# A change to a kernel

A Trainium2 kernel in raw Bass. Each change is traced through the code before it is run; then its result is given, and at the end why.

## The inputs

From the reference program:

~~~python
kernel_name = 'mk_seq_preln_d1_jaxref_r8_59ac3a'
~~~

The reference program's inputs, by name, type and shape:

~~~text
L0_attn_x: float32 [4, 1024, 128]
L0_attn_mask: bool [4, 256]
L0_attn_W_qk: float32 [128, 1024]
L0_attn_W_v: float32 [128, 128]
L0_attn_W_out: float32 [128, 128]
L0_attn_b_out: float32 [128]
L0_attn_conv: float32 [8, 21]
L0_ffn_ew: float32 [6, 3]
L0_ffn_act_w: float32 [6]
L0_ffn_We: float32 [20, 128, 128]
L0_ffn_be: float32 [20, 128]
L0_ffn_Wq: float32 [6, 128, 128]
L0_ffn_Wk: float32 [6, 128, 128]
L0_ffn_Wv: float32 [6, 128, 128]
L0_ffn_Wo: float32 [6, 128, 128]
L0_ffn_ln_g: float32 [128]
L0_ffn_ln_b: float32 [128]
~~~

## The kernel

This version passes the check below. Parts that the changes do not touch are left out, as marked.

~~~python
from collections import namedtuple
from contextlib import ExitStack
import numpy as np
import concourse.bass as bass
from concourse import mybir
F32 = mybir.dt.float32
F32R = mybir.dt.float32r
BF16 = mybir.dt.bfloat16
ACT = mybir.ActivationFunctionType
ALU = mybir.AluOpType
AX = mybir.AxisListType
P = 128
BATCH, TOK, DIM = 4, 1024, 128
HEADS, QUAD, DV = 8, 4, 16
SLOT = 32
CHUNK = 512
NCHUNK = TOK // CHUNK
KB = TOK // P
BPC = CHUNK // P
DQK = 64
MAXPOS = 10
# ... lines 22 to 26 left out
EPS_G = 1e-6
NE = 512
EXT_ROWS = 6
HALF_STEPS = NCHUNK * KB
PIECES = QUAD * KB
ENTRIES = 3 * QUAD
NODES = 6
UNITS = NODES * BATCH
SCALE_B = DV ** -0.5
TERMS = ((0, 0), (0, 1), (1, 0))
MROW_B = DV * len(TERMS)
KROWS_B = MROW_B + 2
# ... lines 39 to 44 stand in the diff
MROWS_B = 4 * D16
BLOCKS = 2 * PIECES
def edges():
    at, out = 0, []
# ... lines 49 to 53 left out
def side(kb, qc):
    r = kb - BPC * qc
# ... lines 56 to 65 left out
    s, lo, hi, at = side(kb, qc)
# ... lines 67 to 69 left out
        lo, at = lo + DQK, at + DQK
    return s, lo, hi, at
def chain(eng, sem, base):
    n = [0]
    def link(ins):
        n[0] += 1
        ins.then_inc(sem, 1)
        eng.wait_ge(sem, base + n[0])
    return link
def program(nc, x, w_qk, w_v, w_out, b_out, conv, conv_rev, ew, act_w, We, be, Wq, Wk, Wv, Wo, ln_g, ln_b,
# ... lines 80 to 82 left out
    x1d = dram("x1d", [BATCH * NCHUNK, P, BPC, DIM])
    node = dram("node", [UNITS + BATCH, P, TOK])
    ext = dram("ext", [EXT_ROWS, HEADS, NE])
    wpd = dram("wpd", [NODES, P, WP_COLS])
    wvd = dram("wvd", [NODES, P, P])
    wfd = dram("wfd", [NODES, P, WF_COLS])
    partd = dram("partd", [2, P, 2, 2, TOK])
    invd = dram("invd", [QUAD, CHUNK])
    x_rows = x.rearrange("b (t p) d -> b p t d", p=P)
    out_rows = out.rearrange("b (t p) d -> b p t d", p=P)
    with ExitStack() as ctx:
        def psum(name, n):
            return ctx.enter_context(nc.psum_tensor(name, [P, n], F32))
        psM = [psum(f"ps_max{i}", TOK) for i in range(2)]
        psP = psum("ps_pair", 2 * CHUNK)
        psS = [psP[:, CHUNK * i:CHUNK * i + CHUNK] for i in range(2)]
        psO = psum("ps_ctx", CHUNK)
        psX = psum("ps_misc", CHUNK)
        sid = ctx.enter_context(nc.sbuf_tensor("ident_sb", [P, P], F32))
        stored = ctx.enter_context(nc.semaphore("node_stored"))
        sb, sem = allocators(nc, ctx)
        units = Units(*([sb(f"{n}{i}", [P, QUAD, TOK], F32R) for i in range(2)] for n in ("qs", "ks")),
                      sb("mx2_b", [P, 2 * BLOCKS]), sb("mx_b", [P, 2 * PIECES]), sb("m32_b", [PIECES, P]),
                      sb("mpart", [PIECES, 2, P], F32R), sb("xv", [P, TOK]), sb("wv_b", [P, P]),
                      [sem("b_stacked0"), sem("b_stacked1")], sem("b_mx_final"),
                      sem("b_mt_ready"), sem("b_mt_copied"), sem("b_mp_done"), [sem("b_mrow0"), sem("b_mrow1")],
                      sem("b_v_in"))
        with nc.sbuf_tensor("tab_scores", [P, 2, 2, 2, HEADS // 2, WIN], F32R) as tabS, \
                nc.sbuf_tensor("tab_maxima", [P, 2, 2, 2, 2, WIN], F32R) as tabM:
# ... lines 112 to 119 stand in the diff
    def sem(name):
        return ctx.enter_context(nc.semaphore(name))
    return sb, sem
def stack_parts(sp, units, partd, w, q):
    heads = slice(2 * q, 2 * q + 2)
    for t, (a, b) in enumerate(TERMS):
        for qk, dst, k in ((0, units.qs, a), (1, units.ks, b)):
            src = partd[w % 2, :, qk, k].rearrange("(j r d) t -> r d j t", r=2, d=DV)
# ... lines 128 to 138 left out
def first_attention(nc, psM, psP, psO, psX, sid, exchange, ident, x_rows, w_qk, w_v, w_out, b_out, conv, conv_rev,
                    ew, act_w, We, be, Wq, Wk, Wv, Wo, ext, x1d, node, tabS, tabM, stored, wpd, wvd, wfd, partd, units):
    EDGES, EDGE = edges(), We.shape[0]
    with ExitStack() as ctx:
        sb, sem = allocators(nc, ctx)
# ... lines 144 to 146 left out
        part = tabM[:, 0].rearrange("p s b j n -> p (s b j n)")[:, 0:2 * TOK].rearrange("p (k n) -> p k n", k=2)
# ... lines 148 to 163 left out
        c32 = sb("c32_a", [P, 2, CHUNK])
# ... lines 165 to 167 left out
        rec = sb("rec_a", [P, CHUNK])
        cn = sb("cn_a", [P, 2, NCHUNK, CHUNK])
        bo = sb("bo", [P, DIM])
        x1 = sb("x1", [P, BPC, DIM])
        stats = sb("stats_a", [P, BPC, 6])
        mv = sb("mv_a", [P, BPC, 2])
        sd = sb("sd_a", [P, BPC])
        rs = sb("rs_a", [P, BPC])
        nt = sb("nt", [P, CHUNK])
# ... lines 177 to 216 left out
        v_ready, v_copied = sem("a_v_ready"), sem("a_v_copied")
        mx_ready, mx_done, mx_biased, mx_final = sem("a_mx_ready"), sem("a_mx_done"), sem("a_mx_biased"), sem("a_mx_final")
        mt_ready, mt_high, mt_copied, mrow = sem("a_mt_ready"), sem("a_mt_high"), sem("a_mt_copied"), sem("a_mrow")
        s_ready, exp_done, pv_done = sem("a_s_ready"), sem("a_exp_done"), sem("a_pv_done")
        cn_alone = sem("a_cn_alone")
        o_copied, den_step, rec_ready, cn_done = sem("a_o_copied"), sem("a_den_step"), sem("a_rec_ready"), sem("a_cn_done")
        fo_ready, fo_copied, x1_ready, x1_out = sem("a_fo_ready"), sem("a_fo_copied"), sem("a_x1_ready"), sem("a_x1_out")
        ve_ready, sd_ready, xh_ready = sem("a_ve_ready"), sem("a_sd_ready"), sem("a_xh_ready")
# ... lines 225 to 230 left out
        LAST = HALVES - 1
        SCORES = 2 * HALF_STEPS
        PJ_ORDER = [(qk, j) for j in range(2) for qk in (1, 0)]
        V_STEP, FIRST_M, END_M, MT_STEP = 4, 2, 13, 14
        UNIT_PJ = {(HALVES - 2, 7): (0, 0), (HALVES - 2, 11): (0, 1), (HALVES - 1, 5): (1, 0), (HALVES - 1, 9): (1, 1)}
        FIRST_U, WITHIN = 3, 52
# ... lines 237 to 252 left out
        def between(hh, s, k):
            unit = UNIT_PJ.get((hh, s)) if k else None
            early = [("unit project", *unit)] if unit else []
            if hh == LAST:
                n = 2 * (HALF_STEPS - FIRST_U)
                first, last = (WITHIN * max(0, 2 * (s - FIRST_U) + k + e) // n for e in (0, 1))
# ... lines 259 to 262 left out
            first, last = (PIECES * min(max(0, 2 * (s - FIRST_M) + k + e), n) // n for e in (0, 1))
# ... lines 264 to 278 left out
        with nc.Block() as block:
            @block.sync
            def _(sp):
# ... lines 282 to 290 left out
                def maxima_tables(q):
                    for s in range(2):
                        first = NE // 2 - (P, MAXPOS)[s] - (P - 1)
                        for odd in range(2):
                            for b in range(2):
                                rows = slice(DQK * odd, DQK * odd + DQK)
# ... lines 297 to 324 left out
                for q in range(2):
                    for i in range(QUAD):
                        rows = Wo[:, (QUAD * q + i) * DV:(QUAD * q + i + 1) * DV, :]
                        at = SLOT * i + DV * q
                        sp.dma_start(wos[at:at + DV], rows.rearrange("c d n -> d c n")).then_inc(wos_in, D16)
                for part_ in range(2):
                    for s in range(2):
                        first = NE // 2 - (P, MAXPOS)[s] - (P - 1)
                        for odd in range(2):
                            for b in range(2):
                                rows = slice(DQK * odd, DQK * odd + DQK)
# ... lines 336 to 364 left out
                def load_rows(f):
                    b, c = f // NCHUNK, f % NCHUNK
                    if f:
                        sp.wait_ge(x1_out, f * D16)
                    sp.dma_start(x1[:], x_rows[b, :, BPC * c:BPC * c + BPC]).then_inc(xr_in, D16)
# ... lines 370 to 442 left out
            def _(pe):
# ... lines 444 to 458 left out
                def unit_project(w, qk):
                    to = slot("unit project", w, qk)
# ... lines 461 to 466 left out
                def unit_maxima(p):
                    if p % PIECES == 0:
                        pe.wait_ge(units.stacked[p // PIECES], STACK)
                    to = slot("unit maxima", 0, p)
                    slot_free("unit maxima", 0, p)
                    pair, qb, kc = p // (BLOCKS // 4), p // 2 % KB, p % 2
                    for odd in range(2):
                        rows = slice(P // 2 * odd, P // 2 * odd + MROW_B)
# ... lines 475 to 483 left out
                def project(hh, n):
# ... lines 485 to 487 left out
                    to = slot("project", hh, n)
# ... lines 489 to 500 left out
                def maxima(hh, p):
# ... lines 502 to 504 left out
                    to = slot("maxima", hh, p)
                    slot_free("maxima", hh, p)
                    windows = windows_of(qb, kc)
                    for odd in range(2):
                        rows = slice(DQK * odd, DQK * odd + DQK)
                        ins = pe.matmul(to[:, CHUNK * odd:CHUNK * odd + CHUNK], qh[q][rows, j, P * qb:P * qb + P],
                                        kh[q][rows, j, CHUNK * kc:CHUNK * kc + CHUNK], start=True, stop=not windows)
                    for half_, s, lo, hi, at in windows:
                        for odd in range(2):
                            rows = slice(DQK * odd, DQK * odd + DQK)
# ... lines 515 to 521 left out
                def score(hh, n):
# ... lines 523 to 526 left out
                    to = slot("score", hh, n)
# ... lines 528 to 531 left out
                    for a, b in ((kh, qh), (kh, ql), (kl, qh), (None, mr)):
                        for odd in range(2):
                            rows = slice(DQK * odd, DQK * odd + DQK)
# ... lines 535 to 537 left out
                    for half_, side_, lo, hi, at in windows:
                        for k in range(2):
                            for odd in range(2):
                                rows = slice(DQK * odd, DQK * odd + DQK)
# ... lines 542 to 597 left out
                def output(f):
                    pe.wait_ge(cn_done, 2 * NCHUNK * (f // NCHUNK) + NCHUNK + f % NCHUNK + 1)
                    for t in range(BPC):
                        ins = pe.matmul(psX[:, P * t:P * t + P], cn[:, 1, f % NCHUNK, P * t:P * t + P], wo[:],
                                        start=True, stop=True)
                    ins.then_inc(fo_ready, 1)
# ... lines 604 to 702 left out
            def _(act):
# ... lines 704 to 712 left out
                def root(f):
                    act.wait_ge(ve_ready, f + 1)
                    act.activation(sd[:], mv[:, :, 1], ACT.Sqrt).then_inc(sd_ready, 1)
                def turned(f):
# ... lines 717 to 828 left out
            def _(dve):
# ... lines 830 to 903 left out
                def extended():
                    dve.wait_ge(cv_in, 2 * D16)
                    link = chain(dve, ext_link, 0)
# ... lines 907 to 940 left out
                def unit_low(w, qk):
                    dve.wait_ge(up_high, 2 * w + qk + 1)
                    nc.vector.scalar_tensor_tensor(part[:, 1], slot("unit project", w, qk)[:],
                                                   wu[:, 2 * P + qk:2 * P + qk + 1], part[:, 0].bitcast(F32),
                                                   ALU.add, ALU.subtract).then_inc(up_low, 1)
# ... lines 946 to 998 left out
                for b in range(2):
                    for odd in range(2):
                        rows, cols = slice(DQK * odd, DQK * odd + DQK), slice(DQK * b, DQK * b + DQK)
# ... lines 1002 to 1031 left out
            def _(pool):
                def normalise(g):
                    hh, c = g // NCHUNK, g % NCHUNK
                    b, q = split(hh)
                    pool.wait_ge(rec_ready, g + 1)
                    if b:
                        pool.wait_ge(fo_ready, NCHUNK * (b - 1) + c + 1)
                    if not q:
                        nc.gpsimd.tensor_tensor(cn[:, 0, c], c32[:, c], rec[:], ALU.mult).then_inc(cn_done, 1)
                        return
                    nc.gpsimd.tensor_tensor(cn[:, 1, c], c32[:, c], rec[:], ALU.mult).then_inc(cn_alone, 1)
                    pool.wait_ge(cn_alone, NCHUNK * b + c + 1)
                    nc.gpsimd.tensor_tensor(cn[:, 1, c], cn[:, 1, c], cn[:, 0, c], ALU.add).then_inc(cn_done, 1)
                nc.gpsimd.memset(eye[:].bitcast(F32), 0.0).then_inc(eye_cleared, 1)
                for q in range(2):
                    nc.gpsimd.memset(mr[q][:].bitcast(F32), 0.0).then_inc(padded, 1)
                nc.gpsimd.memset(minus[:].bitcast(F32), -1.0)
                for q in range(2):
                    nc.gpsimd.memset(wide[q][:], 0.0)
                    if q:
                        pool.wait_ge(wo_ready, NODES)
                    nc.gpsimd.memset(vs[q][:, :, :, DV * (1 - q):DV * (2 - q)], 1.0).then_inc(filled_in, 1)
                def unit_split():
                    pool.wait_ge(units.mt_copied, 1)
                    nc.gpsimd.tensor_tensor(units.mpart[:, 1], units.m32[:], units.mpart[:, 0].bitcast(F32),
                                            ALU.subtract).then_inc(units.mp_done, 1)
                for g in range(NCHUNK * HALVES - 1):
                    normalise(g)
                unit_split()
# ... lines 1061 to 1067 stand in the diff
        vs = [sb(f"vs{i}", [P, KB, HEADS, SLOT]) for i in range(2)]
        pt = sb("pt_b", [P, ENTRIES, CHUNK])
        part = sb("part", [P, 2, 2, TOK], F32R)
        full = sb("full", [P, 2, TOK])
        xq, xk, xf = sb("xq", [P, TOK]), sb("xk", [P, TOK]), sb("xf", [P, TOK])
        wp, wf = sb("wp", [P, WP_COLS]), sb("wf", [P, WF_COLS])
        c32 = sb("c32_b", [P, 2, CHUNK])
        rec = [sb(f"rec_b{q}", [P, CHUNK]) for q in range(2)]
        den, inv = sb("den_b", [P, CHUNK // SLOT]), sb("inv_b", [P, CHUNK // SLOT])
        dent = sb("dent_b", [P, CHUNK])
# ... lines 1078 to 1083 stand in the diff
        spilled = sem("b_spilled")
        v_ready, v_copied = sem("b_v_ready"), sem("b_v_copied")
        mx_ready, mx_done = sem("b_mx_ready"), sem("b_mx_done")
        s_ready, exp_done, pv_done = sem("b_s_ready"), sem("b_exp_done"), sem("b_pv_done")
        cn_alone = sem("b_cn_alone")
        o_copied, cn_done = sem("b_o_copied"), sem("b_cn_done")
# ... lines 1090 to 1095 stand in the diff
        REC = QUAD * D16
        LAST = UNITS - 1
        LAG = (4, 8)
        PLAN = {2: ("turn", 0, 1), 8: ("output", -1, 0), 11: ("project", 2, 0), 14: ("project", 2, 1), 17: ("project", 2, 2),
# ... lines 1100 to 1108 stand in the diff
                if not 0 <= u + ahead <= LAST:
                    kind, ahead, k = "score", 0, n
                out.append((kind, u + ahead, k))
                if kind == "score":
                    n += 2
            return out
        ROUND = [rounds_of(u) for u in range(UNITS)]
        BASE = [sum(len(ROUND[w]) for w in range(u)) for u in range(UNITS + 1)]
        SIZES = []
# ... lines 1118 to 1120 left out
        NM = len(SIZES)
# ... lines 1122 to 1143 left out
        def bank(u, r):
            first = BASE[u] % 2
            return (psM[first], psM[1 - first], psP)[r % 3] if u == LAST else psM[(BASE[u] + r) % 2]
        with nc.Block() as block:
            @block.sync
            def _(sp):
                def row(t, i):
                    return t[one(i)].rearrange("o p n -> (o p) n")
                def load_projection(w):
                    c, query_at = w // BATCH, w
                    key_at = w % BATCH + w // (5 * BATCH) * BATCH
                    if w > 2:
                        sp.wait_ge(pj_copied, PJ * (w - 2))
                    sp.wait_ge(stored, NCHUNK * D16 * (w + 1))
                    sp.dma_start(wp[:], row(wpd, c)).then_inc(p_in, D16)
                    sp.dma_start(xq[:], row(node, query_at)).then_inc(p_in, D16)
                    sp.dma_start(xk[:], row(node, key_at)).then_inc(p_in, D16)
                def load_values(w):
                    c, value_at = w // BATCH, (w // BATCH + 1) // 2 * BATCH + w % BATCH
                    sp.wait_ge(v_ready, 2 * w)
                    sp.wait_ge(stored, NCHUNK * D16 * (w + 1))
                    sp.dma_start(wv[:], row(wvd, c)).then_inc(v_in, D16)
                    sp.dma_start(xv[:], row(node, value_at)).then_inc(v_in, D16)
                def load_residual(u):
                    if u:
                        sp.wait_ge(fin_copied, NCHUNK * u)
                    sp.dma_start(wf[:], row(wfd, u // BATCH)).then_inc(f_in, D16)
                    sp.dma_start(xf[:], row(node, u)).then_inc(f_in, D16)
                def spill(w):
                    sp.wait_ge(split_done, PJ * (w - 1))
                    for q in range(2):
                        sp.wait_ge(stacked[q], STACK * (w - 1))
                    sp.dma_start(partd[w % 2], part[:].bitcast(F32)).then_inc(spilled, D16)
                def stack(w, q):
                    sp.wait_ge(exp_done, exps(w - 2, NS // 2 * (q + 1)))
                    sp.wait_ge(spilled, D16 * (w - 1))
# ... lines 1180 to 1182 left out
                def rows_of(g):
                    sp.wait_ge(o_copied, g + 1)
                    for i in range(QUAD):
                        at = SLOT * i + DV * (1 - g // NCHUNK % 2)
                        sp.dma_start(den[SLOT * i:SLOT * i + SLOT],
                                     c32[at:at + 1, g % 2].rearrange("o (p j) -> o p j", p=SLOT)).then_inc(den_in, D16)
                def spread(g):
# ... lines 1190 to 1192 left out
                    sp.dma_start(invd.rearrange("i (p j) -> (i p) j", p=SLOT), inv[:]).then_inc(inv_out, D16)
                    sp.wait_ge(inv_out, D16 * (g + 1))
                    if g:
                        sp.wait_ge(cn_done, g)
                    q = g // NCHUNK % 2
                    for i in range(QUAD):
                        at = SLOT * i + DV * q
                        sp.dma_start(rec[q][at:at + DV], invd[i:i + 1].to_broadcast([DV, CHUNK])).then_inc(rec_in, D16)
                def store(u, c):
                    sp.wait_ge(fin_copied, NCHUNK * u + c + 1)
                    if u or c:
# ... lines 1204 to 1227 stand in the diff
                        spread(NG * u)
                    if u < LAST:
                        rows_of(NG * u + 1)
                    if u < LAST - 1:
                        stack(u + 2, 0)
                    if u < LAST:
                        spread(NG * u + 1)
                        maxima_rows(u + 1, 0)
                        rows_of(NG * u + 2)
# ... lines 1237 to 1245 stand in the diff
                    qk, c = n // NCHUNK, n % NCHUNK
                    if n == 0:
                        pe.wait_ge(p_in, 3 * D16 * (w - 1))
                    pe.matmul(to, wp[:, P * qk:P * qk + P], (xq, xk)[qk][:, CHUNK * c:CHUNK * c + CHUNK],
                              start=True, stop=True).then_inc(pj_ready, 1)
                def values(w, n, to):
                    if n == 0:
                        pe.wait_ge(v_in, 2 * D16 * (w + 1))
                    for t in range(BPC):
                        kb = BPC * n + t
                        ins = pe.matmul(to[:, P * t:P * t + P], xv[:, P * kb:P * kb + P], wv[:],
                                        start=True, stop=True)
                    ins.then_inc(v_ready, 1)
# ... lines 1259 to 1265 left out
                def maxima(w, p):
                    if p % HALF_M == 0:
                        pe.wait_ge(stacked[p // HALF_M], STACK * (w + 1))
                    if w > 1 or p >= 2:
                        pe.wait_ge(mx_done, NM * (w - 1) + p - 1)
                    at = sum(SIZES[:p])
                    for k in in_turn([(at + k) % 2 for k in range(SIZES[p])]):
                        pair, qb, kc, odd = (at + k) // (BLOCKS // 2), (at + k) // 4 % KB, (at + k) // 2 % 2, (at + k) % 2
                        rows = slice(P // 2 * odd, P // 2 * odd + MROW_B)
# ... lines 1275 to 1278 left out
                def turn_maxima(w, q, to):
                    pe.wait_ge(mx_final, 2 * w + q + 1)
                    pe.transpose(to[0:PIECES, 0:P], mx[:, PIECES * q:PIECES * q + PIECES], sid[:]).then_inc(mt_ready, 1)
                def score(u, n, to):
                    h, qc, kb = QUAD * (n // (NS // 2)) + n % QUAD, n // QUAD // KB % NCHUNK, n // QUAD % KB
                    rows = slice(P // 2 * (h % 2), P // 2 * (h % 2) + KROWS_B)
                    return pe.matmul(to[:, CHUNK * (n % 2):CHUNK * (n % 2) + CHUNK], ks[u % 2][rows, h // 2, P * kb:P * kb + P],
                                     qs[u % 2][rows, h // 2, CHUNK * qc:CHUNK * qc + CHUNK], start=True, stop=True)
                def bank_free(u, r):
                    if u == LAST and r == 2:
                        pe.wait_ge(mx_done, NM * LAST)
# ... lines 1290 to 1303 left out
                    elif kind == "project":
                        pe.wait_ge(pj_copied, PJ * (w - 2) + k + 1)
                    else:
                        pe.wait_ge(fin_copied, NCHUNK * w + k + 1)
                def contexts(S):
                    u, s = S // UNIT_STEPS, S % UNIT_STEPS
                    kb, g = s % KB, S // KB
# ... lines 1311 to 1315 left out
                    for i in range(QUAD):
                        ins = pe.matmul(psO[SLOT * i:SLOT * i + SLOT, :], vs[u % 2][:, kb, QUAD * (s // HALF_STEPS) + i],
                                        pt[:, (QUAD * S + i) % ENTRIES], start=kb == 0, stop=kb == KB - 1)
                    ins.then_inc(pv_done, 1)
                def output(u, c, to):
                    pe.wait_ge(f_in, 2 * D16 * (u + 1))
# ... lines 1322 to 1327 stand in the diff
                            maxima(*m)
                        bank_free(u, r)
                        to = bank(u, r)
                        if kind != "score":
                            last_rows[0] = None
                        if kind == "score":
                            if k % (NS // 2) == 0:
                                pe.wait_ge(mrow[k // (NS // 2)], MROWS_B * (w + 1))
                            for e in in_turn((0, 1)):
                                ins = score(w, k + e, to)
                            ins.then_inc(s_ready, 1)
                        elif kind == "turn":
                            turn_maxima(w, k, to)
                        elif kind == "values":
                            values(w, k, to)
                        elif kind == "project":
                            project(w, k, to[:, 0:CHUNK])
                        else:
                            output(w, k, to[:, 0:CHUNK])
                        for m in pieces_at(u, r, 1):
                            maxima(*m)
# ... lines 1349 to 1360 stand in the diff
                    qk, c = n // NCHUNK, n % NCHUNK
                    act.wait_ge(pj_ready, PJ * (w - 2) + n + 1)
                    if n == 0 and w > 2:
                        act.wait_ge(spilled, D16 * (w - 2))
                    cols = slice(CHUNK * c, CHUNK * c + CHUNK)
                    act.activation(full[:, qk, cols], at, ACT.Identity, bias=wp[:, 2 * P + qk:2 * P + qk + 1])
                    act.activation(part[:, qk, 0, cols], at, ACT.Identity,
                                   bias=wp[:, 2 * P + qk:2 * P + qk + 1]).then_inc(pj_copied, 1)
                def values(w, n, at):
                    act.wait_ge(v_ready, 2 * w + n + 1)
                    for q in range(2):
                        heads = slice(QUAD * q, QUAD * q + QUAD)
                        ins = act.activation(vs[w % 2][:, BPC * n:BPC * n + BPC, heads, DV * q:DV * q + DV],
# ... lines 1374 to 1376 left out
                def turned_maxima(w, q, at):
# ... lines 1378 to 1380 left out
                    elif w:
# ... lines 1382 to 1384 left out
                def output(u, c, at):
                    act.wait_ge(fin_ready, NCHUNK * u + c + 1)
                    if u:
                        act.wait_ge(stored, D16 * (NCHUNK * (u - 1 + BATCH) + c + 1))
                    act.activation(nt[:, c], at, ACT.Identity, bias=wf[:, 2 * P:2 * P + 1]).then_inc(fin_copied, 1)
                def context_copy(g):
                    act.wait_ge(pv_done, KB * (g + 1))
# ... lines 1392 to 1397 stand in the diff
                        if kind == "score":
                            before = UNIT_STEPS * w + k // QUAD - ENTRIES // QUAD + 1
                            if before > 0:
# ... lines 1401 to 1405 left out
                        elif kind == "turn":
                            turned_maxima(w, k, at)
                        elif kind == "values":
                            values(w, k, at[:, 0:CHUNK])
                        elif kind == "project":
                            project(w, k, at[:, 0:CHUNK])
                        else:
                            output(w, k, at[:, 0:CHUNK])
# ... lines 1414 to 1424 stand in the diff
                    dve.wait_ge(mx_ready, NM * (w - 1) + p + 1)
                    at, n = sum(SIZES[:p]), SIZES[p]
                    nc.vector.tensor_reduce(mx2[:, at:at + n], (psP, psX)[p % 2][:, 0:CHUNK * n].rearrange("p (h n) -> p h n", h=n),
                                            AX.X, ALU.max).then_inc(mx_done, 1)
                    if p % HALF_M == HALF_M - 1:
                        q = p // HALF_M
                        dve.wait_ge(mx_done, NM * (w - 1) + p + 1)
# ... lines 1432 to 1436 left out
                def inverse(g):
# ... lines 1438 to 1440 left out
                    nc.vector.reciprocal(inv[:], den[:]).then_inc(inverted, 1)
                def inverse_here(g):
                    k, q = g - NG * LAST, g // NCHUNK % 2
                    dve.wait_ge(o_copied, g + 1)
                    nc.vector.transpose(dent[:], c32[:, g % 2]).then_inc(den_step, 1)
                    dve.wait_ge(den_step, 3 * k + 1)
                    dve.wait_ge(cn_done, g)
                    if not k:
                        dve.wait_ge(inv_out, D16 * g)
                    nc.vector.reciprocal(inv[:], dent[:].rearrange("p (k r) -> p k r", r=SLOT)[:, :, DV * (1 - q)]
                                         ).then_inc(den_step, 1)
                    dve.wait_ge(den_step, 3 * k + 2)
                    nc.vector.tensor_copy(wide[q][:, :, DV * q:DV * q + DV],
# ... lines 1454 to 1459 stand in the diff
                            maxima(*m)
                        g = GROUP_ROUND.get(BASE[u] + r - 9)
                        if g is not None and g < NG * LAST:
                            inverse(g)
                        g = GROUP_ROUND.get(BASE[u] + r)
                        if g is not None and g >= NG * LAST:
# ... lines 1466 to 1471 stand in the diff
                    for q in range(2):
                        ins = nc.vector.memset(vs[i][:, :, QUAD * q:QUAD * q + QUAD, DV * (1 - q):DV * (2 - q)], 1.0)
# ... lines 1474 to 1480 stand in the diff
                    pool.wait_ge(mt_copied, 2 * w + q + 1)
                    nc.gpsimd.tensor_tensor(mpart[:, 1], m32[:], mpart[:, 0].bitcast(F32), ALU.subtract).then_inc(mp_done, 1)
                def split(w, n):
                    qk, c = n // NCHUNK, n % NCHUNK
                    cols = slice(CHUNK * c, CHUNK * c + CHUNK)
                    pool.wait_ge(pj_copied, PJ * (w - 2) + n + 1)
                    nc.gpsimd.tensor_tensor(part[:, qk, 1, cols], full[:, qk, cols], part[:, qk, 0, cols].bitcast(F32),
                                            ALU.subtract).then_inc(split_done, 1)
                def normalise(u, g):
                    if u < LAST:
                        pool.wait_ge(rec_in, REC * (NG * u + g + 1))
                    else:
                        pool.wait_ge(rec_ready, g + 1)
                    if u:
                        pool.wait_ge(fin_ready, NCHUNK * (u - 1) + g % 2 + 1)
                    c, q = g % 2, g // 2
                    if not q:
                        nc.gpsimd.tensor_tensor(cn[:, 0, c], c32[:, c], rec[0][:], ALU.mult).then_inc(cn_done, 1)
                        return
                    nc.gpsimd.tensor_tensor(cn[:, 1, c], c32[:, c], rec[1][:], ALU.mult).then_inc(cn_alone, 1)
                    pool.wait_ge(cn_alone, NCHUNK * u + c + 1)
                    nc.gpsimd.tensor_tensor(cn[:, 1, c], cn[:, 1, c], cn[:, 0, c], ALU.add).then_inc(cn_done, 1)
                def unit(u):
                    split_maxima(u, 1)
                    if u < LAST - 1:
                        for n in range(PJ - 1):
                            split(u + 2, n)
                    if u:
                        normalise(u - 1, NG - 1)
                    if u < LAST - 1:
                        split(u + 2, PJ - 1)
                    normalise(u, 0)
                    if u < LAST:
                        split_maxima(u + 1, 0)
                    normalise(u, 1)
# ... lines 1516 to 1610 stand in the diff
def kernel(**inputs):
    import concourse.bacc as bacc
    from concourse.bass_utils import run_bass_kernel_spmd
# ... lines 1614 to 1622 left out
    out = nc.dram_tensor("out_0", (BATCH, TOK, DIM), F32, kind="ExternalOutput").ap()
    program(nc, *args, out)
    return run_bass_kernel_spmd(nc, [arrays], core_ids=[0]).results[0]["out_0"]
~~~

## The check

Each version is built for the chip and then run in the instruction-level simulator with its race detector on. The run must end, and the outputs must be finite and agree with the reference within bounds. A version can fail by a data race, a semaphore race, a deadlock, NaN or inf, wrong values, a read of memory that it has not written, or a refusal by the build. The simulator fills memory that was never written with NaN and refuses most reads of bytes that still belong to an earlier tile. The race detector takes semaphore waits and drains, with what follows from them, as order. Queue order serves between TensorE's matmuls and transposes, except in the row-tile case below; on another engine it does not order a compute instruction's write after an earlier compute instruction's read, whatever the distance. It also counts as data races, when nothing orders them, two engines on one PSUM bank and 32-partition quadrant, reads included; two matmuls from different row tiles of one tiling mode into one bank and quadrant; and two Pool instructions in which different Q7 cores both read or both write the same 16 partitions, the cores being counted from each operand's start partition. A wait on an engine's compute instruction covers its earlier compute instructions. Most reads of SBUF or PSUM bytes last written under another tensor's name are refused, padding included.

## Change 1, to the kernel above

~~~diff
--- before.py
+++ after.py
@@ -39,6 +39,8 @@
 UNIT_STEPS = 2 * HALF_STEPS
 WP_COLS = 2 * P + 2
 WF_COLS = 2 * P + 1
+PARTS_Y = BATCH * NCHUNK
+Y_SLOTS = 4
 D16 = 16
 Units = namedtuple("Units", "qs ks mx2 mx m32 mpart xv wv stacked mx_final mt_ready mt_copied mp_done mrow v_in")
 STACK = 4 * len(TERMS) * D16
@@ -112,8 +114,7 @@
             first_attention(nc, psM, psP, psO, psX, sid, exchange, ident, x_rows, w_qk, w_v, w_out, b_out, conv, conv_rev,
                             ew, act_w, We, be, Wq, Wk, Wv, Wo, ext, x1d, node, tabS, tabM, stored, wpd, wvd, wfd, partd,
                             units)
-        graph(nc, psM, psP, psO, psX, sid, wpd, wvd, wfd, node, partd, invd, stored, units)
-        finish(nc, psM, sid, node, x1d, ln_g, ln_b, out_rows)
+        graph(nc, psM, psP, psO, psX, sid, wpd, wvd, wfd, node, partd, invd, stored, units, x1d, ln_g, ln_b, out_rows)
 def allocators(nc, ctx):
     def sb(name, shape, dt=F32):
         return ctx.enter_context(nc.sbuf_tensor(name, shape, dt))
@@ -1061,7 +1062,7 @@
                 normalise(NCHUNK * HALVES - 1)
 def one(i):
     return slice(i, i + 1) if isinstance(i, int) else bass.ds(i, 1)
-def graph(nc, psM, psP, psO, psX, sid, wpd, wvd, wfd, node, partd, invd, stored, units):
+def graph(nc, psM, psP, psO, psX, sid, wpd, wvd, wfd, node, partd, invd, stored, units, x1d, ln_g, ln_b, out_rows):
     with ExitStack() as ctx:
         sb, sem = allocators(nc, ctx)
         qs, ks, mx2, mx, m32, mpart, xv, wv, stacked, mx_final, mt_ready, mt_copied, mp_done, mrow, v_in = units
@@ -1078,6 +1079,14 @@
         wide = [sb(f"wide_b{q}", [P, CHUNK // SLOT, SLOT]) for q in range(2)]
         cn = sb("cn_b", [P, 2, NCHUNK, CHUNK])
         nt = sb("nt_b", [P, NCHUNK, CHUNK])
+        gb = sb("gb", [P, 2, DIM])
+        every, diag = sb("every", [P, P]), sb("diag", [P, P])
+        stats, mv = sb("stats_c", [P, BPC, 6]), sb("mv_c", [P, PARTS_Y, BPC, 2])
+        ve, sd, rs = (sb(n, [P, PARTS_Y, BPC]) for n in ("ve_c", "sd_c", "rs_c"))
+        nin = (xq, xk)
+        ym = [t[:, CHUNK * c:CHUNK * c + CHUNK].rearrange("p (t d) -> p t d", t=BPC) for t in (xq, xk, xv, xq) for c in range(NCHUNK)]
+        x1 = part[:].rearrange("p a b n -> p (a b n)").bitcast(F32).rearrange("p (k t d) -> p k t d", k=PARTS_Y, t=BPC)
+        yn = full[:].rearrange("p a (c t d) -> p (a c) t d", c=NCHUNK, t=BPC)
         ones = sem("b_ones")
         p_in, f_in = sem("b_p_in"), sem("b_f_in")
         pj_ready, pj_copied, split_done = sem("b_pj_ready"), sem("b_pj_copied"), sem("b_split_done")
@@ -1090,6 +1099,11 @@
         den_in, inverted, inv_out, rec_in = sem("b_den_in"), sem("b_inverted"), sem("b_inv_out"), sem("b_rec_in")
         den_step, rec_ready = sem("b_den_step"), sem("b_rec_ready")
         fin_ready, fin_copied = sem("b_fin_ready"), sem("b_fin_copied")
+        gb_in, x_in, n_in = sem("c_gb_in"), sem("c_x_in"), [sem("c_n_in0"), sem("c_n_in1")]
+        diag_made, turned, scaled = sem("c_diag_made"), sem("c_turned"), sem("c_scaled")
+        step, y_ready, y_out = sem("c_step"), sem("c_y_ready"), [sem(f"c_y_out{k}") for k in range(Y_SLOTS)]
+        ve_ready, sd_ready, rooted = sem("c_ve_ready"), sem("c_sd_ready"), sem("c_rooted")
+        based, gained = sem("c_based"), sem("c_gained")
         PJ = 2 * NCHUNK
         NS = QUAD * UNIT_STEPS
         NG = 2 * NCHUNK
@@ -1100,9 +1114,12 @@
                 20: ("project", 2, 3), 24: ("output", -1, 1), 30: ("values", 1, 0), 34: ("values", 1, 1), 50: ("turn", 1, 0)}
         FIRST_PLAN = {**PLAN, 0: ("values", 0, 0), 1: ("values", 0, 1), 3: ("turn", 0, 1)}
         del FIRST_PLAN[2]
-        LAST_PLAN = {**PLAN, 63: ("output", 0, 0)}
+        FINISH_AT = {3: 0, 7: 1, 11: 2, 15: 3, 19: 4, 29: 5}
+        ROOT_AT, ROWS_AT = 34, {38 + 4 * k: k for k in range(PARTS_Y - NCHUNK)}
+        BASE_AT = {20 + k: k for k in range(PARTS_Y)}
+        ROOTS = ((0, 6), (6, 7), (7, 8))
         def rounds_of(u):
-            plan = FIRST_PLAN if u == 0 else LAST_PLAN if u == LAST else PLAN
+            plan = FIRST_PLAN if u == 0 else PLAN
             out, n = [], 0
             while n < NS:
                 kind, ahead, k = plan.get(len(out), ("score", 0, n))
@@ -1204,24 +1221,44 @@
                         sp.wait_ge(stored, D16 * (NCHUNK * (u + BATCH) + c))
                     sp.dma_start(node[one(u + BATCH), :, CHUNK * c:CHUNK * c + CHUNK].rearrange("o p n -> (o p) n"),
                                  nt[:, c]).then_inc(stored, D16)
+                def load_turned():
+                    sp.wait_ge(pj_copied, PJ * (LAST - 1))
+                    for b in range(2):
+                        sp.wait_ge(stored, NCHUNK * D16 * (UNITS + b + 1))
+                        sp.dma_start(nin[b][:], node[UNITS + b]).then_inc(n_in[b], D16)
+                def load_rows():
+                    for k, w in enumerate((ln_g, ln_b)):
+                        sp.dma_start(gb[:, k], w.rearrange("(o n) -> o n", o=1).to_broadcast([P, DIM])).then_inc(gb_in, D16)
+                    sp.wait_ge(spilled, D16 * (LAST - 1))
+                    for k in range(PARTS_Y):
+                        sp.dma_start(x1[:, k], x1d[k]).then_inc(x_in, D16)
+                def write(k):
+                    sp.wait_ge(y_ready, k + 1)
+                    sp.dma_start(out_rows[k // NCHUNK, :, BPC * (k % NCHUNK):BPC * (k % NCHUNK) + BPC],
+                                 yn[:, k % Y_SLOTS]).then_inc(y_out[k % Y_SLOTS], D16)
                 def unit(u):
                     if u < LAST - 1:
                         load_projection(u + 2)
                     if u < LAST:
                         load_values(u + 1)
                     maxima_rows(u, 1)
+                    if u == LAST:
+                        load_turned()
                     if u:
                         rows_of(NG * u - 1)
                     if 0 < u < LAST:
                         stack(u + 1, 1)
                     if u:
                         spread(NG * u - 1)
+                    if 0 < u < LAST:
                         store(u - 1, 0)
                     if u < LAST:
                         rows_of(NG * u)
-                    if u:
+                    if 0 < u < LAST:
                         store(u - 1, 1)
                     load_residual(u)
+                    if u == LAST:
+                        load_rows()
                     if u < LAST - 1:
                         spill(u + 2)
                     if u < LAST:
@@ -1237,9 +1274,10 @@
                         spread(NG * u + 2)
                 for u in range(UNITS):
                     unit(u)
-                store(LAST, 0)
-                store(LAST, 1)
-                sp.wait_ge(stored, (UNITS + BATCH) * NCHUNK * D16)
+                for k in range(PARTS_Y):
+                    write(k)
+                for k in range(Y_SLOTS):
+                    sp.wait_ge(y_out[k], PARTS_Y // Y_SLOTS * D16)
             @block.tensor
             def _(pe):
                 def project(w, n, to):
@@ -1322,6 +1360,33 @@
                     pe.wait_ge(cn_done, NG * u + NCHUNK + c + 1)
                     pe.matmul(to, wf[:, 0:P], xf[:, CHUNK * c:CHUNK * c + CHUNK], start=True, stop=False)
                     pe.matmul(to, wf[:, P:2 * P], cn[:, 1, c], start=False, stop=True).then_inc(fin_ready, 1)
+                def turn_output(k):
+                    b, c = k // NCHUNK, k % NCHUNK
+                    if not k:
+                        pe.wait_ge(mx_done, NM * LAST)
+                    if b < 2:
+                        pe.wait_ge(n_in[b], D16)
+                    else:
+                        pe.wait_ge(fin_copied, NCHUNK * (LAST - 1) + c + 1)
+                    pe.wait_ge(scaled, k)
+                    for t in range(BPC):
+                        rows = nin[b][:, CHUNK * c + P * t:CHUNK * c + P * t + P] if b < 2 else nt[:, c, P * t:P * t + P]
+                        ins = pe.transpose(psX[:, P * t:P * t + P], rows, sid[:])
+                    ins.then_inc(turned, 1)
+                def last_residual(c, to):
+                    if not c:
+                        pe.wait_ge(diag_made, 1)
+                        pe.wait_ge(scaled, PARTS_Y - NCHUNK)
+                    for t in range(BPC):
+                        at = CHUNK * c + P * t
+                        pe.matmul(to[:, P * t:P * t + P], xf[:, at:at + P], wf[:, 0:P], start=t == 0, stop=False)
+                        pe.matmul(to[:, P * t:P * t + P], every[:], diag[:], start=False, stop=False)
+                def last_output(c, to):
+                    pe.wait_ge(cn_done, NG * LAST + NCHUNK + c + 1)
+                    for t in range(BPC):
+                        ins = pe.matmul(to[:, P * t:P * t + P], cn[:, 1, c, P * t:P * t + P], wf[:, P:2 * P],
+                                        start=False, stop=t == BPC - 1)
+                    ins.then_inc(turned, 1)
                 def unit(u):
                     for r, (kind, w, k) in enumerate(ROUND[u]):
                         for m in pieces_at(u, r, 0):
@@ -1349,12 +1414,18 @@
                         for S in steps_at(u, r):
                             last_rows[0] = None
                             contexts(S)
+                        if u == LAST and r in FINISH_AT:
+                            turn_output(FINISH_AT[r])
                 for u in range(UNITS):
                     unit(u)
+                last_residual(0, psX)
                 for S in range(steps_at(LAST, len(ROUND[LAST]) - 1).stop, UNIT_STEPS * UNITS):
+                    if S == UNIT_STEPS * UNITS - 2:
+                        last_output(0, psX)
                     contexts(S)
                 pe.wait_ge(exp_done, exps(LAST, NS))
-                output(LAST, 1, psM[0][:, 0:CHUNK])
+                last_residual(1, psM[0])
+                last_output(1, psM[0])
             @block.scalar
             def _(act):
                 def project(w, n, at):
@@ -1392,6 +1463,10 @@
                     if g >= 2:
                         act.wait_ge(cn_done, g - 1)
                     act.activation(c32[:, g % 2], psO[:], ACT.Identity).then_inc(o_copied, 1)
+                def root(n):
+                    first, end = ROOTS[n]
+                    act.wait_ge(ve_ready, end)
+                    act.activation(sd[:, first:end], ve[:, first:end], ACT.Sqrt).then_inc(sd_ready, 1)
                 def unit(u):
                     for r, (kind, w, k) in enumerate(ROUND[u]):
                         at = bank(u, r)
@@ -1414,11 +1489,14 @@
                         g = GROUP_ROUND.get(BASE[u] + r)
                         if g is not None:
                             context_copy(g)
+                        if u == LAST and r == ROOT_AT:
+                            root(0)
                 act.wait_ge(ones, 1)
                 for u in range(UNITS):
                     unit(u)
+                root(1)
                 context_copy(NG * UNITS - 1)
-                output(LAST, 1, psM[0][:, 0:CHUNK])
+                root(2)
             @block.vector
             def _(dve):
                 def maxima(w, p):
@@ -1454,6 +1532,56 @@
                                           inv[:].unsqueeze(2).to_broadcast([P, CHUNK // SLOT, DV])).then_inc(den_step, 1)
                     dve.wait_ge(den_step, 3 * k + 3)
                     nc.vector.transpose(rec[q][:], wide[q][:].rearrange("p k r -> p (k r)")).then_inc(rec_ready, 1)
+                def finish_sums(k):
+                    link = chain(dve, step, 2 * k)
+                    y = (psM[0] if k == PARTS_Y - 1 else psX)[:, 0:CHUNK].rearrange("p (t d) -> p t d", t=BPC)
+                    dve.wait_ge(turned, k + 1)
+                    for t in range(BPC):
+                        ins = nc.vector.bn_stats(stats[:, t], y[:, t])
+                    link(ins)
+                    for t in range(BPC):
+                        ins = nc.vector.bn_aggr(mv[:, k, t], stats[:, t])
+                    link(ins)
+                    nc.vector.tensor_scalar(ve[:, k], mv[:, k, :, 1], EPS_G, None, ALU.add).then_inc(ve_ready, 1)
+                    if k == 4:
+                        dve.wait_ge(v_ready, 2 * UNITS)
+                    elif k >= PARTS_Y - NCHUNK:
+                        dve.wait_ge(y_ready, k - PARTS_Y + NCHUNK + 1)
+                    for t in range(BPC):
+                        ins = nc.vector.tensor_scalar(ym[k][:, t], y[:, t], mv[:, k, t, 0:1], None, ALU.subtract)
+                    ins.then_inc(scaled, 1)
+                def finish_base(k):
+                    if not k:
+                        dve.wait_ge(gb_in, 2 * D16)
+                        dve.wait_ge(x_in, PARTS_Y * D16)
+                    nc.vector.tensor_tensor(x1[:, k], x1[:, k], gb[:, 1].unsqueeze(1).to_broadcast([P, BPC, DIM]), ALU.add
+                                            ).then_inc(based, 1)
+                def finish_inverse(n):
+                    first, end = ROOTS[n]
+                    dve.wait_ge(sd_ready, n + 1)
+                    nc.vector.reciprocal(rs[:, first:end], sd[:, first:end]).then_inc(rooted, 1)
+                    dve.wait_ge(rooted, n + 1)
+                def finish_rows(k):
+                    to = yn[:, k % Y_SLOTS]
+                    dve.wait_ge(scaled, k + 1)
+                    if k >= Y_SLOTS:
+                        dve.wait_ge(y_out[k % Y_SLOTS], k // Y_SLOTS * D16)
+                    elif not k:
+                        dve.wait_ge(split_done, PJ * (LAST - 1))
+                    for t in range(BPC):
+                        ins = nc.vector.scalar_tensor_tensor(to[:, t], ym[k][:, t], rs[:, k, t:t + 1], gb[:, 0], ALU.mult, ALU.mult)
+                    ins.then_inc(gained, 1)
+                    dve.wait_ge(gained, k + 1)
+                    dve.wait_ge(based, k + 1)
+                    nc.vector.tensor_tensor(to, to, x1[:, k], ALU.add).then_inc(y_ready, 1)
+                def diagonal():
+                    dve.wait_ge(f_in, 2 * D16 * UNITS)
+                    nc.vector.tensor_scalar(diag[:], sid[:], wf[:, 2 * P:2 * P + 1], None, ALU.mult).then_inc(diag_made, 1)
+                def normalise():
+                    dve.wait_ge(rec_ready, NG)
+                    nc.vector.tensor_tensor(cn[:, 1, 1], c32[:, 1], rec[1][:], ALU.mult).then_inc(cn_alone, 1)
+                    dve.wait_ge(cn_alone, NCHUNK * UNITS)
+                    nc.vector.tensor_tensor(cn[:, 1, 1], cn[:, 1, 1], cn[:, 0, 1], ALU.add).then_inc(cn_done, 1)
                 def unit(u):
                     for r in range(len(ROUND[u])):
                         for m in pieces_at(u, r, 0):
@@ -1466,6 +1594,18 @@
                             inverse_here(g)
                         for m in pieces_at(u, r, 1):
                             maxima(*m)
+                        if u < LAST:
+                            continue
+                        if r in FINISH_AT:
+                            finish_sums(FINISH_AT[r])
+                        if r in BASE_AT:
+                            finish_base(BASE_AT[r])
+                        if r == ROOT_AT:
+                            diagonal()
+                            finish_inverse(0)
+                        if r in ROWS_AT:
+                            finish_rows(ROWS_AT[r])
+                nc.vector.memset(every[:], 1.0)
                 for i in range(2):
                     nc.vector.memset(wide[i][:], 0.0)
                     nc.vector.memset(rec[i][:], 0.0)
@@ -1474,7 +1614,14 @@
                 ins.then_inc(ones, 1)
                 for u in range(UNITS):
                     unit(u)
+                finish_sums(PARTS_Y - 2)
                 inverse_here(NG * UNITS - 1)
+                normalise()
+                finish_inverse(1)
+                finish_rows(PARTS_Y - 2)
+                finish_sums(PARTS_Y - 1)
+                finish_inverse(2)
+                finish_rows(PARTS_Y - 1)
             @block.gpsimd
             def _(pool):
                 def split_maxima(w, q):
@@ -1516,95 +1663,6 @@
                     normalise(u, 2)
                 for u in range(UNITS):
                     unit(u)
-                normalise(LAST, NG - 1)
-def finish(nc, psM, sid, node, x1d, ln_g, ln_b, out_rows):
-    with ExitStack() as ctx:
-        sb, sem = allocators(nc, ctx)
-        nin = sb("nin", [P, 2, TOK])
-        x1 = sb("x1_c", [P, BATCH, KB, DIM])
-        gb = sb("gb", [P, 2, DIM])
-        yn = sb("yn", [P, 2, KB, DIM])
-        yb = sb("yb", [P, BATCH, KB, DIM])
-        yo = sb("yo", [P, 2, KB, DIM])
-        stats = sb("stats_c", [P, KB, 6])
-        mv = sb("mv_c", [P, KB, 2])
-        sd, rs = sb("sd_c", [P, KB]), sb("rs_c", [P, KB])
-        n_in, x_in = [sem("c_n_in0"), sem("c_n_in1")], [sem(f"c_x_in{b}") for b in range(BATCH)]
-        based, gained = sem("c_based"), sem("c_gained")
-        gb_in, turned, ve_ready, sd_ready, scaled = (
-            sem("c_gb_in"), sem("c_turned"), sem("c_ve_ready"), sem("c_sd_ready"), sem("c_scaled"))
-        step, y_ready, y_out = sem("c_step"), sem("c_y_ready"), sem("c_y_out")
-        LINKS = 3
-        with nc.Block() as block:
-            @block.sync
-            def _(sp):
-                for k, w in enumerate((ln_g, ln_b)):
-                    sp.dma_start(gb[:, k], w.rearrange("(o n) -> o n", o=1).to_broadcast([P, DIM])).then_inc(gb_in, D16)
-                for b in range(BATCH):
-                    if b >= 2:
-                        sp.wait_ge(turned, b - 1)
-                    sp.dma_start(nin[:, b % 2], node[UNITS + b]).then_inc(n_in[b % 2], D16)
-                    for c in range(NCHUNK):
-                        sp.dma_start(x1[:, b, BPC * c:BPC * c + BPC], x1d[NCHUNK * b + c]).then_inc(x_in[b], D16)
-                for b in range(BATCH):
-                    sp.wait_ge(y_ready, b + 1)
-                    sp.dma_start(out_rows[b], yo[:, b % 2]).then_inc(y_out, D16)
-                    sp.wait_ge(y_out, (b + 1) * D16)
-            @block.tensor
-            def _(pe):
-                for b in range(BATCH):
-                    pe.wait_ge(n_in[b % 2], (b // 2 + 1) * D16)
-                    if b >= 2:
-                        pe.wait_ge(scaled, b - 1)
-                    for t in range(KB):
-                        ins = pe.transpose(psM[b % 2][:, P * t:P * t + P], nin[:, b % 2, P * t:P * t + P], sid[:])
-                    ins.then_inc(turned, 1)
-            @block.scalar
-            def _(act):
-                for b in range(BATCH):
-                    act.wait_ge(ve_ready, b + 1)
-                    act.activation(sd[:], mv[:, :, 1], ACT.Sqrt).then_inc(sd_ready, 1)
-            @block.vector
-            def _(dve):
-                for b in range(BATCH):
-                    link = chain(dve, step, LINKS * b)
-                    y = psM[b % 2][:].rearrange("p (t d) -> p t d", t=KB)
-                    dve.wait_ge(turned, b + 1)
-                    for t in range(KB):
-                        ins = nc.vector.bn_stats(stats[:, t], y[:, t])
-                    link(ins)
-                    for t in range(KB):
-                        ins = nc.vector.bn_aggr(mv[:, t], stats[:, t])
-                    link(ins)
-                    nc.vector.tensor_scalar(mv[:, :, 1], mv[:, :, 1], EPS_G, None, ALU.add).then_inc(ve_ready, 1)
-                    dve.wait_ge(sd_ready, b + 1)
-                    link(nc.vector.reciprocal(rs[:], sd[:]))
-                    if b >= 2:
-                        dve.wait_ge(y_ready, b - 1)
-                    for t in range(KB):
-                        ins = nc.vector.tensor_scalar(yn[:, b % 2, t], y[:, t], mv[:, t, 0:1], rs[:, t:t + 1],
-                                                      ALU.subtract, ALU.mult)
-                    ins.then_inc(scaled, 1)
-                    dve.wait_ge(scaled, b + 1)
-            @block.gpsimd
-            def _(pool):
-                def each(k):
-                    return gb[:, k].unsqueeze(1).to_broadcast([P, KB, DIM])
-                def based_on(b):
-                    pool.wait_ge(x_in[b], NCHUNK * D16)
-                    nc.gpsimd.tensor_tensor(yb[:, b], x1[:, b], each(1), ALU.add).then_inc(based, 1)
-                pool.wait_ge(gb_in, 2 * D16)
-                based_on(0)
-                for b in range(BATCH):
-                    if b + 1 < BATCH:
-                        based_on(b + 1)
-                    pool.wait_ge(scaled, b + 1)
-                    nc.gpsimd.tensor_tensor(yn[:, b % 2], yn[:, b % 2], each(0), ALU.mult).then_inc(gained, 1)
-                    pool.wait_ge(gained, b + 1)
-                    pool.wait_ge(based, b + 1)
-                    if b >= 2:
-                        pool.wait_ge(y_out, (b - 1) * D16)
-                    nc.gpsimd.tensor_tensor(yo[:, b % 2], yn[:, b % 2], yb[:, b], ALU.add).then_inc(y_ready, 1)
 _IN = ("L0_attn_x", "L0_attn_W_qk", "L0_attn_W_v", "L0_attn_W_out", "L0_attn_b_out", "L0_attn_conv", "conv_reversed",
        "L0_ffn_ew", "L0_ffn_act_w", "L0_ffn_We", "L0_ffn_be", "L0_ffn_Wq", "L0_ffn_Wk", "L0_ffn_Wv", "L0_ffn_Wo",
        "L0_ffn_ln_g", "L0_ffn_ln_b", "identity", "exchange")
~~~

### Trace

1. The diff, hunk by hunk.
 - Constants: `PARTS_Y` = 8, `Y_SLOTS` = 4.
 - `finish` is merged into `graph`.
 - New tiles: `gb`, `every`, `diag`, `stats`, `mv`, `ve`, `sd`, `rs`. New views: `nin`/`ym` on xq, xk, xv; `x1` on `part`; `yn` on `full`. About 18 semaphores are added.
 - Plans: `LAST_PLAN` goes; `FINISH_AT`, `ROOT_AT`, `ROWS_AT`, `BASE_AT` and `ROOTS` arrive.
 - SP: `load_turned`, `load_rows`, `write`; the stores of units 22 and 23 go.
 - PE: `turn_output`, `last_residual`, `last_output` on psX and psM[0].
 - ACT: `root`; the output of unit 23 goes.
 - DVE: the finishing functions, and the last `normalise`, which Pool loses.

2. Sizes and space. UNITS = 24, LAST = 23, NG = 4, PJ = 4, NS = 128. `x1` needs 8·4·128 = 4096 elements, and `part` holds 2·2·1024. `yn` needs 4·512, equal to `full`. The new tiles add about 3 KiB per partition to a phase of roughly 180 KiB (the largest are qs/ks at 64 KiB, pt at 24, vs and part at 16 each). This is well under the 208 KiB usable.

3. Loading the turned nodes. `load_turned` overwrites xq and xk. It waits `pj_copied >= 4*22`, which covers all projections (units 2 to 23), so PE's reads are over. It then waits stored ≥ 32·25 and 32·26. Stores run through `store(21, 1)` in unit 22, giving nodes 0 to 25 = 26·32. Reachable. Nodes 26 and 27 are no longer stored. Batch 2 is read from `nt`, which unit 22's output fills at rounds 8 and 24 and no later ACT output overwrites. Batch 3 is computed in place.

4. Does PE's wait at round 3 lock up? `turn_output(0)` needs n_in[0]. SP issues that after `spread(90)` of unit 22 and `maxima_rows(23, 1)`, and Pool's `split_maxima(23, 1)` follows `normalise(22, 2)`. Both need DVE's `inverse(90)`, issued nine rounds after group 90's round, while DVE blocks at round 3 in `finish_sums(0)`. The definitions of GROUP_ROUND and steps_at are left out. Unit 22 has 64 + 6 = 70 rounds, and step 23's scores end at round 53. A lag of 4 to 8 rounds gives 57 to 61, plus 9 gives 66 to 70, at latest round 0 of unit 23. Clear by about three rounds. The turn at round 2 precedes the wait, so the maxima rows can arrive.

5. DVE at round 20: `finish_base(0)` waits gb_in and x_in. SP reaches them after `spread(91)` and `load_residual(23)`, which waits fin_copied ≥ 46, that is `output(22, 1)` at round 24. `inverse(91)` is needed: step 31 of unit 22 ends its scores at round 69, plus lag gives round 3 to 7 of LAST, plus 9 gives 12 to 16, before 20. PE and ACT up to round 24 need nothing from DVE later than round 19: `turn_output(4)` needs scaled ≥ 4 (round 15) and fin_copied 45 (round 8). `context_copy(92)` needs cn_done 91, which Pool gives. No cycle.

6. psX. The maxima use it until `mx_done >= NM*LAST`, which the first turn waits for. Each `turn_output(k)` waits scaled ≥ k; DVE's reads follow turned ≥ k+1, and the scaled increment sits on the last read of psX. `last_residual(0)` waits scaled ≥ 6. PE writes and DVE reads alternate, so no bank conflict. psM[0] is written after `exps(LAST, NS)` and read after turned ≥ 8.

7. Accumulation flags: `start=t == 0` on the first matmul clears the whole bank; the columns for t = 1 to 3 find clear bits and overwrite, as the Trainium skill's PSUM page states for `first_mm`. `every`ᵀ·`diag` then adds the bias for each output column, and `last_output` adds cnᵀ·wf. Operands are exactly swapped from `output`, so tokens land on partitions. `every` is set at the start of DVE and covered by diag_made; xf and wf are covered through `f_in` ≥ 768 before diag_made.

8. The statistics: `link` waits after bn_stats and after bn_aggr, so stats is safe to rewrite and mv safe to read; step counts 2k+1 and 2k+2 match eight calls in order. `ve` is a separate tile from mv, so the subtraction's mean is untouched. ROOTS need ve_ready 6, 7 and 8; rooted 1, 2 and 3 follow.

9. `ym` reuse. Slices 0 to 3 overwrite nin columns whose transposes are complete by turned. Slice 4 waits `v_ready` 48, the end of all reads of xv. Slices 6 and 7 return to xq and wait y_ready ≥ 1 and ≥ 2, after `finish_rows` 0 and 1 read them. Closed.

10. Rows. `full` is free at split_done ≥ 88. `part` is overwritten after spilled ≥ 16·22. Slot reuse for k = 4 to 7 waits y_out[k%4] ≥ 16 from `write(k-4)`, which SP can issue once unit 23's loads are out. Each slot semaphore has one DMA in flight. Output slice `BPC*(k%2)` matches the token order of the transposes and x1d[k].

11. The end. Is `last_output(0)` always issued? It sits at S = 766. With a lag of at least 4, step 30's scores at round 64 are not yet consumed at round 66, so S = 766 remains. It waits cn_done 95, from Pool's group 94 and DVE's in-loop `inverse_here(94)`. ACT's `root(1)` needs ve_ready 7, which follows turned 7, not the last context copy. Then `context_copy(95)` frees DVE's `inverse_here(95)`. No cycle.

12. DVE `normalise`. Do two engines incrementing cn_alone and cn_done disturb a wait? Pool's last wait is cn_alone ≥ 47 and its cn_done reaches 95; `inverse_here(95)` waits cn_done ≥ 95 first, so DVE's increments to 48 and 96 follow. Reads of c32 (o_copied 96), rec[1] (rec_ready 4) and cn[:,0,1] are ordered. The old reader of cn[:,1,1], `output(22, 1)`, precedes turned 6, on which DVE has waited. PE's last wait of 96 matches.

13. Operand rules. fp32 transposes write an fp32 bank; each DVE instruction has at most one PSUM tensor; ScalarE Sqrt reads SBUF; Pool touches no PSUM. Legal.

14. Weighing. No race or count mismatch remains. The riskiest access is the round-3 turn on PE, closed by `inverse(90)` landing no later than round 0 of the last unit; it rests on an unseen schedule whose constants fit. The riskiest reuse, `ym` on xq, is closed by the `y_ready` wait. The forecast is a pass.

Verdict before the run: it passes the check (chance of passing: 80 in 100).

### Result

The version passed the check.

## Why change 1 passed

A near version failed with a semaphore race:

~~~text
SemaphoreRace: DVE (I-36446) waits for semaphore $224 c_y_out >= 16, which can be met by SP (I-11745) (incremented it to 16) and also by SP (I-11751) (incremented it to 64): on hardware the wait may pass after either.
~~~

From that version to this one:

~~~diff
--- before.py
+++ after.py
@@ -41,4 +41,5 @@
 WF_COLS = 2 * P + 1
 PARTS_Y = BATCH * NCHUNK
+Y_SLOTS = 4
 D16 = 16
 Units = namedtuple("Units", "qs ks mx2 mx m32 mpart xv wv stacked mx_final mt_ready mt_copied mp_done mrow v_in")
@@ -1101,5 +1102,5 @@
         gb_in, x_in, n_in = sem("c_gb_in"), sem("c_x_in"), [sem("c_n_in0"), sem("c_n_in1")]
         diag_made, turned, scaled = sem("c_diag_made"), sem("c_turned"), sem("c_scaled")
-        step, y_ready, y_out = sem("c_step"), sem("c_y_ready"), sem("c_y_out")
+        step, y_ready, y_out = sem("c_step"), sem("c_y_ready"), [sem(f"c_y_out{k}") for k in range(Y_SLOTS)]
         ve_ready, sd_ready, rooted = sem("c_ve_ready"), sem("c_sd_ready"), sem("c_rooted")
         based, gained = sem("c_based"), sem("c_gained")
@@ -1118,5 +1119,4 @@
         BASE_AT = {20 + k: k for k in range(PARTS_Y)}
         ROOTS = ((0, 6), (6, 7), (7, 8))
-        Y_SLOTS = 4
         def rounds_of(u):
             plan = FIRST_PLAN if u == 0 else PLAN
@@ -1236,5 +1236,5 @@
                     sp.wait_ge(y_ready, k + 1)
                     sp.dma_start(out_rows[k // NCHUNK, :, BPC * (k % NCHUNK):BPC * (k % NCHUNK) + BPC],
-                                 yn[:, k % Y_SLOTS]).then_inc(y_out, D16)
+                                 yn[:, k % Y_SLOTS]).then_inc(y_out[k % Y_SLOTS], D16)
                 def unit(u):
                     if u < LAST - 1:
@@ -1277,5 +1277,6 @@
                 for k in range(PARTS_Y):
                     write(k)
-                sp.wait_ge(y_out, PARTS_Y * D16)
+                for k in range(Y_SLOTS):
+                    sp.wait_ge(y_out[k], PARTS_Y // Y_SLOTS * D16)
             @block.tensor
             def _(pe):
@@ -1565,5 +1566,5 @@
                     dve.wait_ge(scaled, k + 1)
                     if k >= Y_SLOTS:
-                        dve.wait_ge(y_out, (k - Y_SLOTS + 1) * D16)
+                        dve.wait_ge(y_out[k % Y_SLOTS], k // Y_SLOTS * D16)
                     elif not k:
                         dve.wait_ge(split_done, PJ * (LAST - 1))
~~~

The easiest place to break is the reuse of the four `yn` slots. `finish_rows(4)` to `finish_rows(7)` rewrite slots 0 to 3 while the output DMAs of rows 0 to 3 may still be reading them. `write` puts up to four such DMAs in flight, each adding 16.

In the near version all of them increment one `y_out`, and DVE waits `(k - Y_SLOTS + 1) * D16`, which is 16 for k = 4. The message says that wait can be met by the increment to 16 and also by the one to 64. Likely these are the first and fourth writes, so 16 does not show which slot has been read out.

Here `y_out[k % Y_SLOTS]` counts one slot, and `dve.wait_ge(y_out[k % Y_SLOTS], k // Y_SLOTS * D16)` waits 16 on it. The slot's second DMA follows `y_ready` of k+1, which follows that wait, so only the first DMA can give the 16. SP ends with 32 on each of four semaphores.

The deciding rule is in the message; the Trainium skill's DMA page agrees: one semaphore per in-flight slot. On a chip the shared count could let DVE overwrite a slot still being stored (not run).

The trace in hindsight. The forecast was right. Step 10 decided it: "waits y_out[k%4] ≥ 16 from `write(k-4)`", with one DMA in flight per slot semaphore; the near version's race is what that closes. Recounted: 70 rounds in unit 22, 67 in the last, 18 new semaphores, cn_done 96, stored 832 for 26 nodes.

Steps 4, 5 and 11 rested on a guessed meaning of `LAG`, since `steps_at` and `GROUP_ROUND` are left out. The pass settles that this run has no deadlock at round 3, at round 20 or at S = 766; it does not confirm the guessed lag.

To carry over. When a change keeps several output DMAs in flight over a ring of buffers, check that each slot's reuse waits for a count that includes that slot's DMA, and that every increment of the semaphore outside that count is ordered after the wait or after the increments that the wait counts.
